# A change to a kernel

A Trainium2 kernel in raw Bass. Each change is traced through the code before it is run; then its result is given, and at the end why.

## The inputs

The reference program's inputs, by name, type and shape:

~~~text
L0_attn_x: float32 [4, 2048, 256]
L0_attn_Wqkv: float32 [768, 256]
L0_attn_bqkv: float32 [768]
L0_attn_Wpre: float32 [16, 16]
L0_attn_Wpost: float32 [16, 16]
L0_attn_Wout: float32 [256, 256]
L0_attn_bout: float32 [256]
L0_ffn_ln_gamma: float32 [256]
L0_ffn_ln_beta: float32 [256]
L0_ffn_mu: float32 [256, 16, 16]
L0_ffn_scale: float32 [1]
L0_ffn_w1: float32 [16, 256, 64]
L0_ffn_b1: float32 [16, 64]
L0_ffn_w2: float32 [16, 64, 256]
L0_ffn_b2: float32 [16, 256]
~~~

## The kernel

This version passes the check below. Parts that the changes do not touch are left out, as marked.

~~~python
from contextlib import ExitStack
import math
import concourse.bass as bass
from concourse import mybir
import numpy as np
F32 = mybir.dt.float32
F32R = mybir.dt.float32r
F16 = mybir.dt.float16
I32 = mybir.dt.int32
ALU = mybir.AluOpType
ACT = mybir.ActivationFunctionType
X = mybir.AxisListType.X
P = 128
B, N, DIM = 4, 2048, 256
H, HD = 16, 16
HALF = HD // 2
KT = DIM // P
QI = P // H
HQ = QI // 2
HP = P // 2
TI = 16
NIT = N // (TI * QI)
TG = 8
# ... lines 24 to 26 left out
CW = N // NC
# ... lines 28 to 32 left out
GQ = H // 4
E, S, HID = 16, 16, 64
ES = E * S
# ... lines 36 to 41 left out
SSCALE = 1.0 / (ASCALE * KSCALE)
LN_EPS = 1e-5
NORM_EPS2 = 1e-24
# ... lines 45 to 55 stand in the diff
    with ctx:
        def sb(name, shape, dt=F32):
            return ctx.enter_context(nc.sbuf_tensor(name, shape, dt))
        def sem(name):
            return ctx.enter_context(nc.semaphore(name))
# ... lines 61 to 72 left out
        at = sb("at", [P, KT, P])
# ... lines 74 to 85 left out
        wout_s = sb("wout_s", [P, GQ, DIM])
# ... lines 87 to 103 left out
        ot = sb("ot", [P, GQ, P])
        xr = sb("xr", [P, DIM])
        xb = sb("xb", [P, DIM])
        t1 = sb("t1", [P, DIM])
# ... lines 108 to 111 left out
        lg = sb("lg", [P, ES])
        ew = sb("ew", [P, ES])
        cT = sb("cT", [P, KT, P])
        colmax = sb("colmax", [P, ES])
# ... lines 116 to 125 left out
        es_ = sb("es_", [P, 1])
        er = sb("er", [P, 1])
# ... lines 128 to 146 left out
        XN = part(JT * (DIM + 1)).rearrange("p (r d) -> p r d", r=JT)
        LG = pr[:, :, :].rearrange("p a n -> p (a n)").rearrange("p (r e) -> p r e", r=JT)
        CT = part(JT * ES).rearrange("p (r e) -> p r e", r=JT)
# ... lines 150 to 153 left out
        SO = part(KT * DIM).rearrange("p (k d) -> p k d", k=KT)
# ... lines 155 to 163 left out
        psS = ctx.enter_context(nc.psum_tensor("psS", [P, NC, CW], F32))
        psP = ctx.enter_context(nc.psum_tensor("psP", [P, 2, CW], F32))
        psO = ctx.enter_context(nc.psum_tensor("psO", [P, CW], F32))
        psM = ctx.enter_context(nc.psum_tensor("psM", [P, CW], F32))
# ... lines 168 to 176 left out
        s_vc = sem("s_vc")
        s_vh = sem("s_vh")
        s_vl = sem("s_vl")
# ... lines 180 to 185 stand in the diff
        s_mx = sem("s_mx")
        s_exp = sem("s_exp")
        s_nb = sem("s_nb")
# ... lines 189 to 201 left out
        s_mh = sem("s_mh")
        s_ml = sem("s_ml")
        s_F = sem("s_F")
        s_oc = sem("s_oc")
        s_xr = sem("s_xr")
        s_xb = sem("s_xb")
        s_y = sem("s_y")
        s_dv = sem("s_dv")
        s_nw = sem("s_nw")
        s_t1 = sem("s_t1")
# ... lines 212 to 223 left out
        s_CTc = sem("s_CTc")
        s_st = sem("s_st")
        s_ld = sem("s_ld")
        s_ldc = sem("s_ldc")
        s_mp = sem("s_mp")
        s_md = sem("s_md")
# ... lines 230 to 236 stand in the diff
        CONSTS = [(wpre_s[:, :], wpre), (wpost_s[0:HP, :], wpost_2), (wpost_s[HP:P, :], wpost_2),
                  (imask_s[0:HP, :], imask_2), (imask_s[HP:P, :], imask_2), (bqk_s[:, :], bqk),
                  (bv_s[:, :], bv), (wout_s[:, :, :], wout), (bout_s[:, :], bout),
# ... lines 240 to 247 left out
        LEAD = TG - 1
        NW = 8 * NEWTON + 1
# ... lines 250 to 261 left out
        def _(sp):
# ... lines 263 to 275 left out
            for b in range(B):
# ... lines 277 to 279 left out
                def row_load(r):
                    R = b * NIT + r
                    sp.wait_ge(s_xb, R + 1)
                    sp.dma_start(xr[:, :], x[b][r]).then_inc(s_xr, 16)
                def row_stores(r):
                    R = b * NIT + r
                    sp.wait_ge(s_x1, R + 1)
                    sp.dma_start(d_x1[b][r], x1[:, :]).then_inc(s_st, 16)
                    sp.wait_ge(s_xn, R + 1)
                    sp.dma_start(d_xn[b][r], xn[:, :]).then_inc(s_st, 16)
                    sp.wait_ge(s_Lc, R + 1)
# ... lines 291 to 300 stand in the diff
                sp.dma_start(w1_s, w1).then_inc(s_ld, 16)
                sp.dma_start(w2_s, w2).then_inc(s_ld, 16)
                sp.wait_ge(s_st, (b + 1) * (64 * NIT) - 64 + 1)
# ... lines 304 to 314 left out
                sp.dma_start(X1[:, last, :], x1[:, :]).then_inc(s_st, 16)
                sp.wait_ge(s_xn, R + 1)
                sp.dma_start(XN[:, last, 0:DIM], xn[:, :]).then_inc(s_st, 16)
                sp.wait_ge(s_Lc, R + 1)
                sp.dma_start(LG[:, last, :], lg[:, :]).then_inc(s_st, 16)
                sp.wait_ge(s_CTc, R + 1 + 1)
                sp.dma_start(CT[:, last, :], cT[:, :, :].rearrange("p k n -> p (k n)")).then_inc(s_st, 16)
# ... lines 322 to 325 left out
                for q in range(4):
                    sp.wait_ge(s_md, b * MD + MD_OUT + q + 1)
                    sp.dma_start(out[b][4 * q:4 * q + 4].rearrange("r p d -> p r d"),
                                 X1[:, 4 * q:4 * q + 4, :]).then_inc(s_out, 16)
            sp.wait_ge(s_out, B * 64 + 1)
            sp.wait_ge(s_w, (B + 1) * 64)
        @block.gpsimd
        def _(g):
# ... lines 334 to 338 left out
            with g.Fori(0, B) as b:
                for c in range(NC):
# ... lines 341 to 355 left out
                    g.tensor_tensor(Q[:, 1, n], tc, td, ALU.add).then_inc(s_rq, 1)
# ... lines 357 to 370 left out
                def mixq_high(it, t):
# ... lines 372 to 374 left out
                    g.tensor_copy(AH[:, t % TG, :, :], at[:, :, :]).then_inc(s_A, 1)
                def mixq_low(it, t):
                    T = (b * NIT + it) * TI + t
                    g.wait_ge(s_A, T * 4 + 3 + 1)
                    g.tensor_tensor(AL[:, t % TG, :, :], at[:, :, :], AH[:, t % TG, :, :],
                                    ALU.subtract).then_inc(s_A, 1)
                def add_bias(r):
                    R = b * NIT + r
                    g.wait_ge(s_xr, R * 16 + 16)
                    g.wait_ge(s_t1, R + 1)
                    g.tensor_tensor(xb[:, :], xr[:, :], bout_s[:, :], ALU.add).then_inc(s_xb, 1)
                def newton(r, n0, n1, v, y, z, last):
                    R = b * NIT + r
                    for n in range(n0, n1):
                        g.wait_ge(s_nw, R * NW + n + 1)
                        m = (n - 4 * NEWTON) % 4 if n >= 4 * NEWTON else n % 4
                        if n == last:
                            g.tensor_tensor(z, y, scale_s[:, :], ALU.mult).then_inc(s_nw, 1)
                        elif m == 0:
                            g.tensor_tensor(z, y, y, ALU.mult).then_inc(s_nw, 1)
                        elif m == 1:
                            g.tensor_tensor(z, z, v, ALU.mult).then_inc(s_nw, 1)
                        elif m == 2:
                            apart(g)
                            g.tensor_scalar(z, z, -0.5, 1.5, ALU.mult, ALU.add).then_inc(s_nw, 1)
# ... lines 400 to 425 stand in the diff
                        g.wait_ge(s_D, (T - 1) * 2 + 1)
                    g.tensor_tensor(pl[:, t % 2, NL:N], pr[:, t % 2, NL:N], ph[:, t % 2, NL:N],
                                    ALU.subtract).then_inc(s_plg, 1)
# ... lines 429 to 433 left out
                def total(T, t):
# ... lines 435 to 439 left out
                    g.tensor_tensor(tot[:, p:p + 1], ws[:, p, 0:1], ws[:, p, 1:2], ALU.add).then_inc(s_tot, 1)
# ... lines 441 to 455 left out
                    apart(g)
                    g.tensor_copy(rh[:, t % 4, :, :], rp[:, :, :]).then_inc(s_rh, 1)
                def post_low(T, t):
# ... lines 459 to 465 stand in the diff
                    if one:
                        lower_bound(T - 1, t_1)
                    if live:
# ... lines 469 to 475 stand in the diff
                    if live:
                        mixq_high(it, t + LEAD)
                    if one:
                        post_high(T - 1, t_1, first and t < 5)
                    if live:
# ... lines 481 to 505 stand in the diff
                g.drain()
        @block.scalar
        def _(a):
            barrier(a, 1)
            with a.Fori(0, B) as b:
                for c in range(NC):
                    if c >= 2:
                        a.wait_ge(s_rq, b * (6 * NC) + 6 * (c - 1))
                    for f in range(2):
                        a.wait_ge(s_qk, b * (4 * NC) + 4 * c + 2 + f + 1)
                        a.activation(raw[c % 2][:, f, :], psS[:, f, :], ACT.Identity,
                                     bias=bqk_s[:, f:f + 1]).then_inc(s_raw, 1)
                    if c == 0:
                        a.wait_ge(s_out, b * 64 + 1)
# ... lines 520 to 527 left out
                def bound(T, t, h):
                    p = t % 2
                    a.wait_ge(s_mx, T * 2 + h + 1 + 1)
                    a.activation(nb[:, p, h:h + 1], top[:, p, h:h + 1], ACT.Copy, bias=LIFT * math.log(2.0),
                                 scale=-SSCALE).then_inc(s_nb, 1)
# ... lines 533 to 544 left out
                def factor(T, t, early):
# ... lines 546 to 549 left out
                    a.activation(ff[:, p, :], nb[:, p, :], ACT.Exp, bias=nm[:, p:p + 1], scale=-1.0).then_inc(s_f, 1)
                def mixed_high(T, t, c, Gd):
# ... lines 552 to 556 left out
                    a.activation(PT[:, hf * JH:(hf + 1) * JH, :, 0, i0:i0 + HQ],
                                 psP[:, ih, :].rearrange("p (j g i) -> p j g i", j=JH, g=H),
                                 ACT.Copy, scale=MDROP).then_inc(s_mh, 1)
# ... lines 560 to 565 left out
                def turn(r):
                    R = b * NIT + r
                    a.wait_ge(s_xuT, R + 1)
                    a.activation(xuT[:, :, :], psM[:, 0:DIM].rearrange("p (k n) -> p k n", k=KT),
                                 ACT.Copy).then_inc(s_xuTc, 1)
                def weigh(r):
                    R = b * NIT + r
                    a.wait_ge(s_nrm, R + 1)
                    a.activation(ew[:, :], lg[:, :], ACT.Exp, bias=nrm[:, 0:1], scale=1.0,
                                 accum_out=es_[:, 0:1]).then_inc(s_E, 1)
                def store_c(r):
                    R = b * NIT + r
# ... lines 578 to 584 stand in the diff
                    def mixed(c):
                        if not (first and t < 2):
                            mixed_high(T - 2, (t - 2) % TI, c, G + (t - 2) // TG)
                    mixed(0)
                    mixed(1)
                    if live:
                        bound(T, t, 0)
                        exps(T, t, 0, early)
                        highs(T, t, 0, early)
                    mixed(2)
                    mixed(3)
                    if live:
                        bound(T, t, 1)
# ... lines 598 to 616 stand in the diff
                for q in range(4):
                    a.wait_ge(s_md, b * MD + MD_SUB + q + 1)
                    v = LG[:, 4 * q:4 * q + 4, :]
                    a.activation(v, v, ACT.Exp).then_inc(s_ma, 1)
                a.wait_ge(s_md, b * MD + MD_HZ)
                for e2 in range(2):
                    rows = slice(e2 * HID, (e2 + 1) * HID)
                    a.activation(HDg[rows, :, e2 * S:(e2 + 1) * S], HB[rows, :, :], ACT.Gelu)\
# ... lines 625 to 627 left out
        def _(v):
            v.wait_ge(s_const, 16 * len(CONSTS))
            v.tensor_scalar(wout_s[:, :, :], wout_s[:, :, :], 1.0 / PSCALE, None, ALU.mult).then_inc(s_setup, 1)
# ... lines 631 to 644 left out
            v.tensor_scalar(mv_, psM[:, 0:ES], NORM_EPS2, None, ALU.max).then_inc(s_setup, 1)
# ... lines 646 to 661 left out
            with v.Fori(0, B) as b:
                v.memset(colmax[:, :], LOW).then_inc(s_dv, 1)
                for c in range(NC):
# ... lines 665 to 668 left out
                    for f, (q0, q1), bias in ((0, (kc0, ks0), b0), (1, (ks1, kc1), b1_)):
                        v.wait_ge(s_qk, b * (4 * NC) + 4 * c + f + 1)
                        for dst, tab in (((q0, cos_s), (q1, sin_s)), ((q0, sin_s), (q1, cos_s)))[f]:
                            v.scalar_tensor_tensor(out=dst, in0=psS[:, 2 + f, :], scalar=bias, in1=tab[:, n_],
                                                   op0=ALU.add, op1=ALU.mult).then_inc(s_kp, 1)
                    v.wait_ge(s_kp, b * (4 * NC) + 4 * c + 4)
                    v.tensor_tensor(kr0, kc0, ks1, ALU.subtract).then_inc(s_rk, 1)
                    v.tensor_tensor(kr1, ks0, kc1, ALU.add).then_inc(s_rk, 1)
                    for h in range(2):
                        n_v = b * (2 * NC) + 2 * c + h
                        v.wait_ge(s_v, n_v + 1)
                        v.tensor_tensor(vb[h].rearrange("p j g d -> p j (g d)"),
                                        psP[:, h, :].rearrange("p (j d) -> p j d", j=2),
                                        bv_s[:, :].unsqueeze(1).broadcast_to([P, 2, DIM]),
                                        ALU.add).then_inc(s_vc, 1)
# ... lines 684 to 696 left out
                def mixed_low(T, t, c):
                    v.wait_ge(s_mh, T * NC + c + 1 + 1)
# ... lines 699 to 701 left out
                    v.scalar_tensor_tensor(out=PT[:, js, :, 1, i0:i0 + HQ],
                                           in0=psP[:, ih, :].rearrange("p (j g i) -> p j g i", j=JH, g=H),
                                           scalar=MDROP, in1=PT[:, js, :, 0, i0:i0 + HQ],
                                           op0=ALU.mult, op1=ALU.subtract).then_inc(s_ml, 1)
                def out_copy(Gd, half, R):
                    v.wait_ge(s_F, (Gd + 1) * NC + NC)
                    v.wait_ge(s_y, R + 1)
                    v.tensor_reduce(ot[:, :, half * GI:(half + 1) * GI],
                                    psO[:, :].rearrange("p (q s i) -> p q i s", q=GQ, s=2), X,
                                    ALU.add).then_inc(s_oc, 1)
                def recip(T, t):
                    p = t % 2
                    v.wait_ge(s_tot, T + 1 + 1)
                    v.reciprocal(rc[:, p:p + 1], tot[:, p:p + 1]).then_inc(s_rec, 1)
                def low(T, t, h, early):
                    cs = (slice(0, N2), slice(N2, NL))[h]
                    v.wait_ge(s_ph, T * 2 + h + 1 + 1)
                    if not early:
# ... lines 720 to 727 stand in the diff
                def after(R, step):
                    v.wait_ge(s_dv, R * DV + STEPS.index(step) + 1 + b + 1)
                def residual(r):
# ... lines 731 to 737 stand in the diff
                    done(v.bn_stats(st[:, :], t1[:, :]))
                def aggr(r):
                    R = b * NIT + r
                    after(R, "stats")
                    apart(v)
                    done(v.bn_aggr(mv[:, :], st[:, :]))
                def variances(r):
                    R = b * NIT + r
                    after(R, "aggr")
                    done(v.tensor_scalar(vr[:, 0:1], mv[:, 1:2], LN_EPS, None, ALU.add))
                    done(v.tensor_scalar(vr[:, 1:2], mv[:, 1:2], 1.0 + LN_EPS, LN_EPS * LN_EPS,
                                         ALU.mult, ALU.add))
                def halve1(r):
                    R = b * NIT + r
                    after(R, "var2")
                    done(v.tensor_scalar(ir[:, :], vr[:, :].bitcast(I32), 1, None, ALU.logical_shift_right))
                def seed1(r):
                    R = b * NIT + r
                    after(R, "half1")
                    v.tensor_scalar(yr[:, :].bitcast(I32), ir[:, :], -1.0, MAGIC, ALU.mult, ALU.add).then_inc(s_seed, 1)
                def centre(r):
                    done(v.scalar_tensor_tensor(out=t2[:, :], in0=t1[:, :], scalar=mv[:, 0:1], in1=gamma_s[:, :],
                                                op0=ALU.subtract, op1=ALU.mult))
                def norm1(r):
                    R = b * NIT + r
                    v.wait_ge(s_nw, R * NW + 4 * NEWTON + 1)
                    v.wait_ge(s_st, R * 64 + 1)
                    v.tensor_scalar(x1[:, :], t1[:, :], mv[:, 0:1], yr[:, 0:1],
                                    ALU.subtract, ALU.mult).then_inc(s_x1, 1)
                def norm2(r):
                    R = b * NIT + r
                    after(R, "centre")
                    v.scalar_tensor_tensor(out=xn[:, :], in0=t2[:, :], scalar=yr[:, 1:2], in1=beta_s[:, :],
                                           op0=ALU.mult, op1=ALU.add).then_inc(s_xn, 1)
                    v.sem_inc(s_dv, 1)
                def squares(r):
                    R = b * NIT + r
                    v.wait_ge(s_xn, R + 1)
                    done(v.tensor_tensor_reduce(out=t2[:, :], in0=xn[:, :], in1=xn[:, :], scale=1.0,
                                                scalar=0.0, op0=ALU.mult, op1=ALU.add,
                                                accum_out=tt[:, 0:1]))
                def bound(r):
                    R = b * NIT + r
                    after(R, "squares")
                    done(v.tensor_scalar(vq[:, :], tt[:, 0:1], NORM_EPS2, None, ALU.max))
                def halve2(r):
                    R = b * NIT + r
                    after(R, "var3")
                    done(v.tensor_scalar(iq[:, :], vq[:, :].bitcast(I32), 1, None, ALU.logical_shift_right))
                def seed2(r):
                    R = b * NIT + r
                    after(R, "half2")
                    v.tensor_scalar(yq[:, :].bitcast(I32), iq[:, :], -1.0, MAGIC, ALU.mult, ALU.add).then_inc(s_sq, 1)
                def keep(r):
                    R = b * NIT + r
                    v.wait_ge(s_L, R + 1)
                    v.wait_ge(s_nw, R * NW + NW + 1)
                    v.tensor_scalar(lg[:, :], psM[:, 0:ES], zq[:, 0:1], None, ALU.mult).then_inc(s_Lc, 1)
                def row_max(r):
                    R = b * NIT + r
# ... lines 798 to 857 stand in the diff
                    t_1, t_2 = (t - 1) % TI, (t - 2) % TI
                    if live:
# ... lines 860 to 890 stand in the diff
                    step(NIT - 1)
                m0 = b * MD
                v.wait_ge(s_mp, b * MP + MP_MAXT)
                v.tensor_reduce(cm, psM[:, 0:ES].rearrange("p (k n) -> p k n", k=KT), X, ALU.max).then_inc(s_md, 1)
# ... lines 895 to 898 left out
                v.tensor_copy(MB, psM[:, 0:ES]).then_inc(s_md, 1)
                v.wait_ge(s_md, m0 + MD_MB)
                v.wait_ge(s_ld, b * 96 + 96)
                v.wait_ge(s_st, (b + 1) * (64 * NIT) + 1)
# ... lines 903 to 908 left out
                v.reciprocal(rslot, psS[:, 0:2, DIM:DIM + 1].rearrange("p k a -> p (k a)")).then_inc(s_md, 1)
# ... lines 910 to 915 left out
                v.tensor_tensor(HB, psS[:, 3, 0:EP * S].rearrange("p (a s) -> p a s", a=EP),
                                b1_s.unsqueeze(2).broadcast_to([P, EP, S]), ALU.add).then_inc(s_md, 1)
                v.memset(HDg, 0.0).then_inc(s_md, 1)
                v.wait_ge(s_mp, b * MP + MP_SO)
                v.tensor_tensor(SO, psP[:, :, 0:DIM], b2_s, ALU.add).then_inc(s_md, 1)
                v.wait_ge(s_ldc, b * 32 + 32)
                for r in range(JT):
                    v.wait_ge(s_mp, b * MP + MP_SO + r + 1)
                    v.tensor_tensor(X1[:, r, :], psS[:, r % 4, 0:DIM], X1[:, r, :], ALU.add).then_inc(s_md, 1)
# ... lines 925 to 949 left out
                for r in range(JT):
                    done = v.tensor_scalar(X1[:, r, :], X1[:, r, :], mv2[:, r, 0:1], ya[:, r:r + 1],
# ... lines 952 to 955 left out
        def _(pe):
            pe.wait_ge(s_setup, 7)
            for k in range(KT):
                mm = pe.matmul(psM[:, 0:ES], ones[:, :], big[:, k * ES:(k + 1) * ES], start=k == 0, stop=k == KT - 1)
            mm.then_inc(s_setup, 1)
            barrier(pe, 1)
            with pe.Fori(0, B) as b:
                pe.wait_ge(s_w, b * 64 + 64)
                for c in range(NC):
                    xc = xT_s[c % 2]
                    pe.wait_ge(s_xT[c % 2], b * (8 * NC) + 16 * (c // 2) + 16)
                    for f in (2, 3, 0, 1):
# ... lines 968 to 972 left out
                        for k in range(KT):
                            mm = pe.matmul(psS[:, f, :], wqk_s[:, k, f * P:(f + 1) * P], xc[:, k, :],
                                           start=k == 0, stop=k == KT - 1)
                        mm.then_inc(s_qk, 1)
                    for h in range(2):
                        if c >= 1:
                            pe.wait_ge(s_vc, b * (2 * NC) + 2 * (c - 1) + h + 1)
                        for j in range(2):
                            for k in range(KT):
                                j0 = (2 * h + j) * P
                                mm = pe.matmul(psP[:, h, j * DIM:(j + 1) * DIM], xc[:, k, j0:j0 + P],
# ... lines 984 to 989 left out
                def scores(T, t, c, fresh):
# ... lines 991 to 996 left out
                    for A_, K_ in ((AH, KH), (AL, KH), (AH, KL)):
                        for k in range(KT):
                            mm = pe.matmul(psS[:, c, :], A_[:, k8, k, :], K_[:, k, c * CW:(c + 1) * CW],
                                           start=n == 0, stop=n == 5)
                            n += 1
                    mm.then_inc(s_S, 1)
                def turn(T, t, hf, fresh):
                    if hf == 0:
                        pe.wait_ge(s_rl, T + 1 + 1)
                        pe.wait_ge(s_pl, T * 2 + 1 + 1)
                    else:
                        pe.wait_ge(s_pl, T * 2 + 2 + 1)
                        pe.wait_ge(s_plg, T + 1 + 1)
                    if not fresh:
                        pe.wait_ge(s_ml, T * NC + 2 * hf + 1)
                    for j in range(JH):
                        cs = slice((hf * JH + j) * P, (hf * JH + j + 1) * P)
                        for n, (p_, r_) in enumerate(((ph, rh), (ph, rl), (pl, rh))):
                            for ih in range(2):
                                rows = slice(ih * HP, (ih + 1) * HP)
                                mm = pe.matmul(psP[:, ih, j * HP:(j + 1) * HP], p_[rows, t % 2, cs],
                                               r_[rows, t % 4, hf, :], start=n == 0, stop=n == 2,
                                               tile_position=(ih * HP, 0))
                    mm.then_inc(s_D, 1)
                def output(Tn, Gd, pieces):
                    if 0 in pieces:
                        pe.wait_ge(s_oc, Gd + 1)
                    for c in pieces:
                        pe.wait_ge(s_ml, Tn * NC - NC + c // 2 * 2 + 2 + 1)
                        for j in range(c * JC, (c + 1) * JC):
                            for q in range(GQ):
                                for w in range(4):
                                    g_ = 4 * q + w
                                    mm = pe.matmul(psO[32 * w:32 * w + 32, q * P:(q + 1) * P],
                                                   V[:, j, g_, :, :], PT[:, j, g_, :, :],
                                                   start=j == 0 and q == 0, stop=j == JT - 1,
                                                   skip_group_check=True, tile_position=(0, 32 * w))
                        mm.then_inc(s_F, 1)
# ... lines 1035 to 1047 stand in the diff
                def logits(r):
                    R = b * NIT + r
                    pe.wait_ge(s_xuTc, R + 1)
                    for k in range(KT):
                        mm = pe.matmul(psM[:, 0:ES], xuT[:, k, :], mu_s[:, k, :], start=k == 0, stop=k == KT - 1)
                    mm.then_inc(s_L, 1)
                def turn_c(r):
                    R = b * NIT + r
                    pe.wait_ge(s_C, R + 1)
# ... lines 1057 to 1063 stand in the diff
                    fresh = first and t == 2
                    def pieces(*which):
                        if t % TG == 2 and not (first and t < TG):
                            output(T - 2, (b * NIT + it) * 2 + t // TG - 1, which)
                    if live:
                        scores(T, t, 0, first and t < 1)
                    pieces(0)
                    if live:
                        scores(T, t, 1, first and t < 1)
# ... lines 1073 to 1103 stand in the diff
                for k in range(KT):
                    mm = pe.transpose(psM[:, k * P:(k + 1) * P], colmax[:, k * P:(k + 1) * P], ident[:, :])
                mm.then_inc(s_mp, 1)
                pe.wait_ge(s_md, b * MD + MD_DG)
                for k in range(KT):
                    mm = pe.matmul(psM[:, k * P:(k + 1) * P], ones[:, :], dg[:, k, :], start=True, stop=True)
                mm.then_inc(s_mp, 1)
                for r in range(JT):
                    if r % 4 == 0:
                        pe.wait_ge(s_ma, b * MA + r // 4 + 1)
                    for k in range(KT):
                        mm = pe.matmul(psS[:, k, 0:DIM + 1], LG[:, r, k * P:(k + 1) * P], XN[:, r, :],
                                       start=r == 0, stop=r == JT - 1)
                mm.then_inc(s_mp, 1)
                pe.wait_ge(s_md, b * MD + MD_SI)
                for k in range(KT):
                    for h in range(KT):
                        o0 = h * ES + k * P
                        mm = pe.transpose(psS[:, 2, o0:o0 + P], si[:, k, h * P:(h + 1) * P], ident[:, :])
                mm.then_inc(s_mp, 1)
                pe.wait_ge(s_md, b * MD + MD_SIT)
                for e in range(E):
                    e2, a_ = e % 2, e // 2
                    for k in range(KT):
                        mm = pe.matmul(psS[e2 * HID:(e2 + 1) * HID, 3, a_ * S:(a_ + 1) * S],
                                       w1_s[:, k, e, :], siT[:, k, e * S:(e + 1) * S],
                                       start=k == 0, stop=k == KT - 1)
                mm.then_inc(s_mp, 1)
                pe.wait_ge(s_ma, b * MA + MA)
                for a_ in range(EP):
                    w = a_ % 4
                    mm = pe.matmul(psP[32 * w:32 * w + 32, a_ // 4, 0:DIM], HDg[:, a_, :], w2_s[:, a_, :],
                                   start=True, stop=True)
                mm.then_inc(s_mp, 1)
                pe.wait_ge(s_md, b * MD + MD_SO)
                pe.wait_ge(s_ldc, b * 32 + 32)
                for r in range(JT):
                    if r >= 4:
                        pe.wait_ge(s_md, b * MD + MD_ROW + 2 * (r - 4) + 1)
                    for k in range(KT):
                        mm = pe.matmul(psS[:, r % 4, 0:DIM], CT[:, r, k * P:(k + 1) * P], SO[:, k, :],
                                       start=k == 0, stop=k == KT - 1)
                    mm.then_inc(s_mp, 1)
# ... lines 1147 to 1155 left out
def kernel(**inputs):
# ... lines 1157 to 1161 left out
    rows = np.concatenate([order, order + HALF, DIM + order, DIM + order + HALF])
# ... lines 1163 to 1190 left out
~~~

## The check

Each version is built for the chip and then run in the instruction-level simulator with its race detector on. The run must end, and the outputs must be finite and agree with the reference within bounds. A version can fail by a data race, a semaphore race, a deadlock, NaN or inf, wrong values, a read of memory that it has not written, or a refusal by the build. The simulator fills memory that was never written with NaN and refuses most reads of bytes that still belong to an earlier tile. The race detector takes semaphore waits and drains, with what follows from them, as order. Queue order serves between TensorE's matmuls and transposes, except in the row-tile case below; on another engine it does not order a compute instruction's write after an earlier compute instruction's read, whatever the distance. It also counts as data races, when nothing orders them, two engines on one PSUM bank and 32-partition quadrant, reads included; two matmuls from different row tiles of one tiling mode into one bank and quadrant; and two Pool instructions in which different Q7 cores both read or both write the same 16 partitions, the cores being counted from each operand's start partition. A wait on an engine's compute instruction covers its earlier compute instructions. Most reads of SBUF or PSUM bytes last written under another tensor's name are refused, padding included.

## Change 1, to the kernel above

~~~diff
--- before.py
+++ after.py
@@ -45,11 +45,17 @@
 MAGIC = 1597463007.0
 LOW = -3.0e38
 NEWTON = 3
-PE_SLOT = dict(y=3, turn_u=11, logits=12, turn_c=15)
-ACT_SLOT = dict(turn_u=11, weigh=13, turn_c=15)
-DVE_SLOT = dict(residual=4, stats=4, seed1=5, centre=6, norm1=8, norm2=8, squares=8, seed2=9,
-                keep=12, weigh=13, combine=14)
-POOL_SLOT = dict(bias=1, root1=6, root2=10)
+FIRST = dict(bias=1, y=3, residual=10, root1=(11, 4))
+LATER = dict(norm=2, root2=(3, 4), turn_u=4, logits=5, keep=10, weigh=11, combine=12, turn_c=13)
+LATER_END = dict(norm=2, root2=(3, 2), turn_u=5, logits=5, keep=6, weigh=6, combine=7, turn_c=7)
+WHOLE = dict(bias=1, y=3, residual=4, root1=(6, 2), norm=9, root2=(10, 2), turn_u=11, logits=12, keep=12,
+             weigh=13, combine=14, turn_c=15)
+def in_work(it):
+    if it == NIT:
+        return []
+    if it == NIT - 1:
+        return [(it - 2, LATER_END), (it - 1, WHOLE)]
+    return [(r, at) for r, at in ((it - 2, LATER), (it - 1, FIRST)) if r >= 0]
 def seq_layer(nc, x, xT, wqk, wv, bqk, bv, wpre, wpost, imask, wout, bout, gamma, beta, mu, scale,
               w1, b1, w2, b2, cos_t, sin_t, ident_d, out):
     ctx = ExitStack()
@@ -180,6 +186,7 @@
         s_rk = sem("s_rk")
         s_kh = sem("s_kh")
         s_rq = sem("s_rq")
+        s_er = sem("s_er")
         s_kp = sem("s_kp")
         s_A = sem("s_A")
         s_S = sem("s_S")
@@ -230,7 +237,7 @@
         s_ma = sem("s_ma")
         s_out = sem("s_out")
         FROM_ONE = [s_A, s_nb, s_nm, s_ws, s_f, s_tot, s_rec, s_r0, s_rp, s_rh, s_rl, s_pl, s_plg, s_D, s_F, s_y, s_mx, s_exp, s_ph,
-                    s_mh, s_ml, s_oc, s_CTc, s_t1, s_xb, s_st, s_nw, s_out]
+                    s_mh, s_ml, s_oc, s_CTc, s_t1, s_xb, s_st, s_nw, s_out, s_er]
         block = ctx.enter_context(nc.Block())
         wpost_2 = wpost.rearrange("(p two) g -> p two g", two=2)[:, 0, :]
         imask_2 = imask.rearrange("(p two) i -> p two i", two=2)[:, 0, :]
@@ -291,10 +298,10 @@
                     sp.dma_start(d_lg[b][r], lg[:, :]).then_inc(s_st, 16)
                     sp.wait_ge(s_CTc, R + 1 + 1)
                     sp.dma_start(d_ct[b][r], cT[:, :, :]).then_inc(s_st, 16)
+                row_load(0)
                 with sp.Fori(0, NIT - 1) as r:
-                    row_load(r)
+                    row_load(r + 1)
                     row_stores(r)
-                row_load(NIT - 1)
                 tiles = (b + 1) * (NIT * TI)
                 last = NIT - 1
                 sp.wait_ge(s_A, tiles * 4 + 1)
@@ -400,26 +407,28 @@
                         else:
                             g.tensor_tensor(y, y, z, ALU.mult).then_inc(s_nw, 1)
                 def root1(r, n0, n1):
-                    if n0 == 0:
+                    if n0 == 0 < n1:
                         g.wait_ge(s_seed, b * NIT + r + 1)
                     newton(r, n0, n1, vr[:, :], yr[:, :], zr[:, :], -1)
                 def root2(r, n0, n1):
-                    if n0 == 0:
+                    if n0 == 0 < n1:
                         g.wait_ge(s_sq, b * NIT + r + 1)
                     newton(r, 4 * NEWTON + n0, 4 * NEWTON + n1, vq[:, :], yq[:, :], zq[:, :], NW - 1)
-                def roots(t, r, place):
-                    if r is None:
-                        return
-                    k = t - POOL_SLOT["root1"]
-                    if 0 <= k < 2:
-                        a0, a1 = ((0, 2), (2, 3), (3, 5), (5, 6))[place]
-                        root1(r, 6 * k + a0, 6 * k + a1)
-                    k = t - POOL_SLOT["root2"]
-                    if 0 <= k < 2:
-                        a0, a1 = ((0, 2), (2, 3), (3, 5), (5, 6))[place]
-                        root2(r, 6 * k + a0, 6 * k + a1)
-                        if k == 1 and place == 3:
-                            root2(r, 12, 13)
+                def roots(it, t, place):
+                    for r, at in in_work(it):
+                        for root, key in ((root1, "root1"), (root2, "root2")):
+                            if key not in at:
+                                continue
+                            t0, slots = at[key]
+                            k = t - t0
+                            if not 0 <= k < slots:
+                                continue
+                            n = 4 * NEWTON // slots
+                            cuts = ((0, 2, 3, 5, 6), (0, 1, 1, 2, 3))[slots == 4]
+                            a0, a1 = cuts[place], cuts[place + 1]
+                            root(r, n * k + a0, n * k + a1)
+                            if key == "root2" and k == slots - 1 and place == 3:
+                                root2(r, 4 * NEWTON, 4 * NEWTON + 1)
                 def low(T, t, early):
                     g.wait_ge(s_ph, T * 2 + 2 + 1)
                     if not early:
@@ -459,7 +468,7 @@
                     g.wait_ge(s_rh, T + 1 + 1)
                     g.tensor_tensor(rl[:, t % 4, :, :], rp[:, :, :], rh[:, t % 4, :, :],
                                     ALU.subtract).then_inc(s_rl, 1)
-                def slot(it, t, first, work, live=True):
+                def slot(it, t, first, live=True):
                     T = (b * NIT + it) * TI + t
                     one = not (first and t < 1)
                     t_1 = (t - 1) % TI
@@ -469,7 +478,7 @@
                         mixq(it, t + LEAD, first and t + LEAD < TG)
                     if one:
                         total(T - 1, t_1)
-                    roots(t, work, 0)
+                    roots(it, t, 0)
                     if one:
                         weights(T - 1, t_1)
                         post(T - 1, t_1)
@@ -481,25 +490,22 @@
                         mixq_low(it, t + LEAD)
                     if one:
                         post_low(T - 1, t_1)
-                    roots(t, work, 1)
+                    roots(it, t, 1)
                     if one:
                         low(T - 1, t_1, first and t < 3)
-                    roots(t, work, 2)
-                    if work is not None and t == POOL_SLOT["bias"]:
-                        add_bias(work)
-                    roots(t, work, 3)
+                    roots(it, t, 2)
+                    for r, at in in_work(it):
+                        if t == at.get("bias"):
+                            add_bias(r)
+                    roots(it, t, 3)
                 for t in range(LEAD):
                     mixq(0, t, True)
                     mixq_high(0, t)
                     mixq_low(0, t)
-                for t in range(TI):
-                    slot(0, t, True, None)
-                for it in range(1, NIT - 1):
+                for it in range(NIT):
                     for t in range(TI):
-                        slot(it, t, False, it - 1)
-                for t in range(TI):
-                    slot(NIT - 1, t, False, NIT - 2, t + LEAD < TI)
-                slot(NIT, 0, False, None, False)
+                        slot(it, t, it == 0, it < NIT - 1 or t + LEAD < TI)
+                slot(NIT, 0, False, False)
                 add_bias(NIT - 1)
                 root1(NIT - 1, 0, 4 * NEWTON)
                 root2(NIT - 1, 0, 4 * NEWTON + 1)
@@ -578,7 +584,7 @@
                     a.wait_ge(s_CT, R + 1)
                     a.activation(cT[:, :, :], psM[:, 0:ES].rearrange("p (k n) -> p k n", k=KT),
                                  ACT.Copy).then_inc(s_CTc, 1)
-                def slot(it, t, first, work, live=True):
+                def slot(it, t, first, live=True):
                     T = (b * NIT + it) * TI + t
                     G = (b * NIT + it) * 2
                     early = first and t < 2
@@ -598,19 +604,18 @@
                         exps(T, t, 1, early)
                         highs(T, t, 1, early)
                         factor(T, t, early)
-                    if work is not None and t == ACT_SLOT["turn_u"]:
-                        turn(work)
-                    if work is not None and t == ACT_SLOT["weigh"]:
-                        weigh(work)
-                    if work is not None and t == ACT_SLOT["turn_c"]:
-                        store_c(work)
-                for t in range(TI):
-                    slot(0, t, True, None)
-                for it in range(1, NIT):
+                    for r, at in in_work(it):
+                        if t == at.get("turn_u"):
+                            turn(r)
+                        if t == at.get("weigh"):
+                            weigh(r)
+                        if t == at.get("turn_c"):
+                            store_c(r)
+                for it in range(NIT):
                     for t in range(TI):
-                        slot(it, t, False, it - 1)
-                slot(NIT, 0, False, None, False)
-                slot(NIT, 1, False, None, False)
+                        slot(it, t, it == 0)
+                slot(NIT, 0, False, False)
+                slot(NIT, 1, False, False)
                 turn(NIT - 1)
                 weigh(NIT - 1)
                 store_c(NIT - 1)
@@ -720,8 +725,7 @@
                         v.wait_ge(s_D, (T - 2) * 2 + h + 1 + 1)
                     v.tensor_tensor(pl[:, t % 2, cs], pr[:, t % 2, cs], ph[:, t % 2, cs], ALU.subtract)\
                         .then_inc(s_pl, 1)
-                STEPS = ("stats", "aggr", "var1", "var2", "half1", "centre", "norm2", "squares", "var3", "half2",
-                         "column", "recip")
+                STEPS = ("stats", "aggr", "var1", "var2", "half1", "centre", "norm2", "squares", "var3", "half2")
                 DV = len(STEPS)
                 def done(ins):
                     ins.then_inc(s_dv, 1)
@@ -731,7 +735,7 @@
                     R = b * NIT + r
                     v.wait_ge(s_y, R + 1 + 1)
                     v.wait_ge(s_xb, R + 1 + 1)
-                    v.tensor_tensor(t1[:, :], psM[:, 0:DIM], xb[:, :], ALU.add).then_inc(s_t1, 1)
+                    v.tensor_tensor(t1[:, :], psM[:, DIM:2 * DIM], xb[:, :], ALU.add).then_inc(s_t1, 1)
                 def stats(r):
                     R = b * NIT + r
                     v.wait_ge(s_t1, R + 1 + 1)
@@ -798,60 +802,53 @@
                     v.wait_ge(s_Lc, R + 1)
                     v.tensor_reduce(nrm[:, 0:1], lg[:, :], X, ALU.max, negate=True).then_inc(s_nrm, 1)
                 def column(r):
-                    done(v.tensor_tensor(colmax[:, :], colmax[:, :], lg[:, :], ALU.max))
+                    v.tensor_tensor(colmax[:, :], colmax[:, :], lg[:, :], ALU.max).then_inc(s_er, 1)
                 def esum(r):
                     R = b * NIT + r
                     v.wait_ge(s_E, R + 1)
-                    done(v.reciprocal(er[:, 0:1], es_[:, 0:1]))
+                    v.reciprocal(er[:, 0:1], es_[:, 0:1]).then_inc(s_er, 1)
                 def combine(r):
                     R = b * NIT + r
-                    after(R, "recip")
+                    v.wait_ge(s_er, R * 2 + 2 + 1)
                     v.tensor_scalar(ew[:, :], ew[:, :], er[:, 0:1], None, ALU.mult).then_inc(s_C, 1)
-                def rows(t, r, place):
-                    if r is None:
-                        return
-                    D_ = DVE_SLOT
-                    if place == 0:
-                        if t == D_["seed1"]:
-                            variances(r)
-                    elif place == 1:
-                        if t == D_["residual"]:
-                            residual(r)
-                        if t == D_["norm1"]:
-                            norm1(r)
-                        if t == D_["weigh"]:
-                            row_max(r)
-                        if t == D_["combine"]:
-                            esum(r)
-                        if t == D_["seed2"]:
-                            bound(r)
-                        if t == D_["centre"]:
-                            centre(r)
-                    elif place == 2:
-                        if t == D_["stats"]:
-                            stats(r)
-                        if t == D_["seed1"]:
-                            halve1(r)
-                        if t == D_["norm2"]:
-                            norm2(r)
-                        if t == D_["weigh"]:
-                            column(r)
-                        if t == D_["combine"]:
-                            combine(r)
-                        if t == D_["seed2"]:
-                            halve2(r)
-                    elif place == 3:
-                        if t == D_["keep"]:
-                            keep(r)
-                        if t == D_["seed1"]:
-                            seed1(r)
-                        if t == D_["squares"]:
-                            squares(r)
-                        if t == D_["seed2"]:
-                            seed2(r)
-                        if t == D_["stats"]:
-                            aggr(r)
-                def slot(it, t, first, work, live=True):
+                def rows(it, t, place):
+                    for r, at in in_work(it):
+                        if place == 0:
+                            if t == at.get("norm"):
+                                norm1(r)
+                                norm2(r)
+                            if t == at.get("keep"):
+                                keep(r)
+                            if t == at.get("residual"):
+                                residual(r)
+                        elif place == 1:
+                            if t == at.get("norm"):
+                                squares(r)
+                            if t == at.get("keep"):
+                                row_max(r)
+                            if t == at.get("residual"):
+                                stats(r)
+                            if t == at.get("combine"):
+                                esum(r)
+                        elif place == 2:
+                            if t == at.get("norm"):
+                                bound(r)
+                                halve2(r)
+                            if t == at.get("keep"):
+                                column(r)
+                            if t == at.get("residual"):
+                                aggr(r)
+                                variances(r)
+                            if t == at.get("combine"):
+                                combine(r)
+                        elif place == 3:
+                            if t == at.get("norm"):
+                                seed2(r)
+                            if t == at.get("residual"):
+                                halve1(r)
+                                seed1(r)
+                                centre(r)
+                def slot(it, t, first, live=True):
                     T = (b * NIT + it) * TI + t
                     two = not (first and t < 2)
                     one = not (first and t < 1) and (live or t < 1)
@@ -860,31 +857,29 @@
                         half_max(T, t, 0)
                     if one:
                         recip(T - 1, t_1)
-                    rows(t, work, 0)
+                    rows(it, t, 0)
                     if t % TG == 3 and not (first and t < TG):
                         out_copy((b * NIT + it) * 2 + t // TG - 1, (t // TG + 1) % 2, b * NIT + it - (1 if t < TG else 0))
                     if two:
                         mixed_low(T - 2, t_2, 0)
                         mixed_low(T - 2, t_2, 1)
-                    rows(t, work, 1)
+                    rows(it, t, 1)
                     if one:
                         low(T - 1, t_1, 1, first and t < 3)
                     if live:
                         half_max(T, t, 1)
-                    rows(t, work, 2)
+                    rows(it, t, 2)
                     if two:
                         mixed_low(T - 2, t_2, 2)
                         mixed_low(T - 2, t_2, 3)
                     if live:
                         low(T, t, 0, first and t < 2)
-                    rows(t, work, 3)
-                for t in range(TI):
-                    slot(0, t, True, None)
-                for it in range(1, NIT):
+                    rows(it, t, 3)
+                for it in range(NIT):
                     for t in range(TI):
-                        slot(it, t, False, it - 1)
-                slot(NIT, 0, False, None, False)
-                slot(NIT, 1, False, None, False)
+                        slot(it, t, it == 0)
+                slot(NIT, 0, False, False)
+                slot(NIT, 1, False, False)
                 out_copy((b + 1) * (NIT * 2) - 1, 1, b * NIT + NIT - 1)
                 for step in (residual, stats, aggr, variances, halve1, seed1, centre, norm1, norm2, squares, bound,
                              halve2, seed2, keep, row_max, column, esum, combine):
@@ -1035,13 +1030,14 @@
                 def y(r):
                     R = b * NIT + r
                     pe.wait_ge(s_oc, R * 2 + 2 + 1)
-                    pe.wait_ge(s_CTc, R + 1)
+                    pe.wait_ge(s_t1, R + 1)
                     for q in range(GQ):
-                        mm = pe.matmul(psM[:, 0:DIM], ot[:, q, :], wout_s[:, q, :], start=q == 0, stop=q == GQ - 1)
+                        mm = pe.matmul(psM[:, DIM:2 * DIM], ot[:, q, :], wout_s[:, q, :], start=q == 0, stop=q == GQ - 1)
                     mm.then_inc(s_y, 1)
                 def turn_u(r):
                     R = b * NIT + r
                     pe.wait_ge(s_xn, R + 1)
+                    pe.wait_ge(s_CTc, R + 1)
                     for k in range(KT):
                         mm = pe.transpose(psM[:, k * P:(k + 1) * P], xn[:, k * P:(k + 1) * P], ident[:, :])
                     mm.then_inc(s_xuT, 1)
@@ -1057,7 +1053,7 @@
                     for k in range(KT):
                         mm = pe.transpose(psM[:, k * P:(k + 1) * P], ew[:, k * P:(k + 1) * P], ident[:, :])
                     mm.then_inc(s_CT, 1)
-                def slot(it, t, first, work, live=True):
+                def slot(it, t, first, live=True):
                     T = (b * NIT + it) * TI + t
                     two = not (first and t < 2)
                     t_2 = (t - 2) % TI
@@ -1073,31 +1069,35 @@
                     pieces(1)
                     if two:
                         turn(T - 2, t_2, 0, fresh)
-                    if work is not None and t == PE_SLOT["turn_u"]:
-                        turn_u(work)
+                    for r, at in in_work(it):
+                        if t == at.get("turn_u"):
+                            if at is LATER_END:
+                                pe.wait_ge(s_t1, b * NIT + r + 1 + 1 + 1)
+                            turn_u(r)
                     if live:
                         scores(T, t, 2, first and t < 1)
                     pieces(2)
                     if live:
                         scores(T, t, 3, first and t < 1)
                     pieces(3)
-                    if work is not None and t == PE_SLOT["logits"]:
-                        logits(work)
+                    for r, at in in_work(it):
+                        if t == at.get("logits"):
+                            logits(r)
                     if two:
                         turn(T - 2, t_2, 1, False)
-                    if work is not None and t == PE_SLOT["y"]:
-                        y(work)
-                    if work is not None and t == PE_SLOT["turn_c"]:
-                        turn_c(work)
-                for t in range(TI):
-                    slot(0, t, True, None)
-                for it in range(1, NIT):
+                    for r, at in in_work(it):
+                        if t == at.get("y"):
+                            y(r)
+                        if t == at.get("turn_c"):
+                            turn_c(r)
+                for it in range(NIT):
                     for t in range(TI):
-                        slot(it, t, False, it - 1)
-                slot(NIT, 0, False, None, False)
-                slot(NIT, 1, False, None, False)
+                        slot(it, t, it == 0)
+                slot(NIT, 0, False, False)
+                slot(NIT, 1, False, False)
                 Tl = (b * NIT + NIT) * TI
                 output(Tl, (b + 1) * (NIT * 2) - 1, range(NC))
+                pe.wait_ge(s_CTc, (b + 1) * NIT)
                 for work in (y, turn_u, logits, turn_c):
                     work(NIT - 1)
                 pe.wait_ge(s_CTc, (b + 1) * NIT + 1)
~~~

### Trace

1. Hunks in diff order.
- Slot dicts become FIRST, LATER, LATER_END and WHOLE, selected by `in_work(it)`.
- A new semaphore `s_er` is added and put in FROM_ONE.
- SP: `row_load(0)` is hoisted; the loop loads `r + 1`, then stores `r`.
- Pool: `roots(it, t, place)` with 2- or 4-slot cuts; `add_bias` is placed by `in_work`.
- ACT: turn, weigh and store_c are placed by `in_work`, still at the slot end.
- DVE: STEPS loses column and recip (10 left, now on `s_er`); `residual` reads `psM[:, DIM:2 * DIM]`; `rows` is regrouped.
- PE: `y` writes `psM[:, DIM:2 * DIM]` and waits `s_t1` instead of `s_CTc`; `turn_u` gains the `s_CTc` wait; a LATER_END `s_t1` wait and a tail `s_CTc` wait are added.

2. Schedule by hand. NIT = 2048/(16*8) = 16.
- it=0: nothing.
- it=1: (0, FIRST).
- it=2: (0, LATER), (1, FIRST).
- it=14: (12, LATER), (13, FIRST).
- it=15: (13, LATER_END), (14, WHOLE).
- Row 15 runs in the tail.
Every row gets each step once, in row order.

3. `s_er`: column and esum each add one, in that order, on DVE. combine waits `R * 2 + 2 + 1`; with the initial one, row 0 waits for 3, which is both increments. That same wait covers the colmax write before the next row's column. The counts agree.

4. `s_dv`: does any row interleave its ten steps with another's? Row r does stats, aggr, var1, var2, half1, centre at slot 10, then norm2, squares, var3, half2 at slot 2 of the next iteration, before row r+1's stats. At it=15, row 13 normalises at slot 2 and row 14's residual is at slot 4. `norm2` waits on centre before `v.sem_inc(s_dv, 1)`, so no count is filled early.

5. `s_nw`: NW = 25. With four slots n = 3, and cuts 0,1,1,2,3 give 0..1, none, 1..2, 2..3 at the four places. k = 3 ends at 12, and the extra 12..13 closes the root. Row order is root1(r), root2(r), root1(r+1), so the count is monotone. `n0 == 0 < n1` keeps the seed wait only where an instruction is issued.

6. SP: `row_load(r + 1)` waits for add_bias(r), which is in iteration r+1 slot 1. row_stores(r-1) ends with store_c(r-1) at iteration r+1 slot 13, after which xr for r+1 loads in time for iteration r+2 slot 1. No cycle arises there.

7. psM is one tensor, and PE, ACT and DVE all use it. Is residual(it-1) at slot 10 ordered with turn_u and logits of it-2? On DVE `keep(r)` for it-2 comes first in place 0 and waits `s_L`, so those PE writes are finished, and the ACT read between them too. turn_c at 13 waits `s_C`, from combine, which follows residual. In it=15, turn_u(13) waits `s_t1` at b*16+16, which is residual(14).

8. Does `y` lack order after store_c of the older row, its `s_CTc` wait being gone? In iteration it+1 slot 3, PE has run `turn(T-2, t_2, 0)`, which waits `s_pl`. DVE's low waited `s_ph`, made by ACT's highs of slot 1, after store_c at slot 13 of the previous iteration. That chain orders the bank. Each group in psM is contiguous on PE and closed before the next, so `y`'s `start` breaks no open accumulation group.

9. Now each PE wait inside a slot against the other queues. LATER: turn_u 4, logits 5. WHOLE: turn_u 11, logits 12. LATER_END: `turn_u=5, logits=5`, both in one slot. Does ACT's evacuation fit between them?
PE slot 5 of it=15 issues: scores 0, scores 1, `turn(T - 2, t_2, 0, fresh)`, `turn_u(13)`, scores 2, scores 3, `logits(13)`, then `turn(T - 2, t_2, 1, False)`.
`logits` begins with `pe.wait_ge(s_xuTc, R + 1)`. `s_xuTc` is raised only by ACT's `turn(r)`.

10. ACT slot 5 issues mixed(0), mixed(1), bound/exps/highs for h=0, `mixed(2)`, `mixed(3)`, then bound, exps, highs for h=1, factor, and only then `turn(r)` for `t == at.get("turn_u")`. `mixed(2)` is `mixed_high(T - 2, 3, 2, ...)`, the evacuation of psP into the hf=1 half of PT. psP's hf=1 content is what PE's `turn(T - 2, 3, 1)` writes, ending in `mm.then_inc(s_D, 1)`. The wait lines of `mixed_high` (552 to 556) are left out, but c=2 must follow that PE group: PE's hf=1 turn itself waits `s_ml` at `T * NC + 2 * hf + 1`, i.e. mixed_low 0 and 1, which confirms that c=2,3 belong to hf=1.

11. The cycle: PE logits(13) waits for ACT turn(13). ACT turn(13) stands behind ACT mixed(2) in a strict-FIFO queue. mixed(2) waits for PE turn(T-2, hf=1), which PE issues after logits(13). The Trainium skill's TensorE page says matmuls start and complete in program order, so PE cannot pass the blocked one. `two` holds at it=15, so the hf=1 turn is really there. The finding holds for b = 0 on any schedule.

12. Do other slots share the fault? LATER and WHOLE put logits one slot later, where ACT's turn needs only the previous slot's PE work; both run free. LATER_END `turn_c=7` with `combine=7`: combine sits at DVE place 2, needing scores 2 and 3 and the hf=0 turn, all earlier in PE slot 7; turn_c is last in the slot. `keep=6` with `weigh=6`: weigh is at the ACT slot end, after row_max at place 1. Neither closes a loop.

13. Weighing: the bank sharing in psM, the semaphore counts and the row-buffer lifetimes all hold. The one fault is the cycle between PE and ACT in slot 5 of the last iteration of the first batch, met on every schedule, with no earlier race found. The forecast is a hang there, resting on the unseen `s_D` wait in `mixed_high`; were that wait absent, the evacuation would be unordered instead.

Verdict before the run: it deadlocks (chance of passing: 4 in 100).

### Result

The version deadlocked.

~~~text
DeadlockException: Deadlock detected!
simulate(): machine quiescent with 16 timeline(s) still parked — deadlock:
  Core 0: PE waits for ACT, ACT waits for PE.
  The program has branches, so an instruction said to be still to come may never run.
  Core 0: PE is stuck at I-83691 (Matmult, kernel.py:1048): s_xuTc (Sem151) is 13 and must be >= 14. ACT I-17699 (Activation, kernel.py:575) adds 1 on each pass of its loop, and ACT is stuck in that loop at I-26062; 15 more instructions would add to it.
  Core 0: ACT is stuck at I-26062 (Activation, kernel.py:563): s_D (Sem135) is 488 and must be >= 489. PE I-39515 (Matmult, kernel.py:1012) adds 1 on each pass of its loop, and PE is stuck in that loop at I-83691; 511 more instructions would add to it.
  Core 0: DVE is stuck at I-38282 (TensorScalarPtr, kernel.py:707): s_mh (Sem136) is 975 and must be >= 976. ACT I-16311 (Activation, kernel.py:563) adds 1 on each pass of its loop, and ACT is stuck in that loop at I-26062; 1023 mo
~~~

## Trying a fix

Steps 9 to 11 hold. PE's `s_xuTc` 13 of 14 is `logits(13)`; ACT's `s_D` 488 of 489 is `mixed(2)` for T-2 = 243, behind `logits=5` in PE slot 5. Moving `turn_u` to 4, as LATER does, supplies the missing slot and leaves `keep` untouched.

~~~diff
--- before.py
+++ after.py
@@ -48,5 +48,5 @@
 FIRST = dict(bias=1, y=3, residual=10, root1=(11, 4))
 LATER = dict(norm=2, root2=(3, 4), turn_u=4, logits=5, keep=10, weigh=11, combine=12, turn_c=13)
-LATER_END = dict(norm=2, root2=(3, 2), turn_u=5, logits=5, keep=6, weigh=6, combine=7, turn_c=7)
+LATER_END = dict(norm=2, root2=(3, 2), turn_u=4, logits=5, keep=6, weigh=6, combine=7, turn_c=7)
 WHOLE = dict(bias=1, y=3, residual=4, root1=(6, 2), norm=9, root2=(10, 2), turn_u=11, logits=12, keep=12,
              weigh=13, combine=14, turn_c=15)
~~~

ACT now reaches `turn(13)` at the end of slot 4, needing only PE work ahead of `logits(13)`. The new risk is the `s_t1` wait in PE slot 4: `residual(14)` runs at place 0, after `y(14)` of slot 3 and scores 0 and 1, so no cycle appears and the bank stays ordered. No count moves. A race hidden behind the hang, perhaps around `y` without its `s_CTc` wait, is the remaining doubt. Chance of passing: 84 in 100.

The patched version passed the check.

The run confirms that `turn_u=4` removes the cycle, with the rest of the change kept; the patched version was not run on a chip. It cures the fault: ACT's `turn(13)` now ends slot 4, and the PE work it stands behind is issued before `logits(13)` in slot 5. The price is an earlier wait on PE: the `s_t1` wait for `residual(14)` now stands before scores 2 and 3 of slot 4. Another place, untried, is `logits=6` beside `keep=6`, as `WHOLE` pairs them at 12.

## Why change 1 failed

The rule comes from the code's waits and the Trainium skill's queue order: matmuls start in program order and ScalarE is strict FIFO. In a round trip from PE to ACT and back, PE may not wait for ACT's part ahead of PE work that ACT awaits before that part. A chip would therefore hang too (not run). Before the change, `turn_u=11` and `logits=12` kept the two apart, so the hf=1 turn of slot 11, which ACT awaits before its `turn`, was issued before `logits`.

The trace in hindsight. Steps 9 to 11 decided it, with the right cause. Step 10 rested on the left-out wait in `mixed_high`, and the result settles that doubt: ACT stops there on `s_D`. It also ends step 13's alternative, an unordered evacuation. The failing run stopped before it could test the other closures (semaphore counts, psM sharing, row buffers) to the end; the patched version, which keeps that code, passed the check.

To carry over. When work on two in-order engines is moved to new slots, write out each engine's issue order within the slot. In a hand-off to the other engine and back, as from `turn_u` to `logits`, the wait for the return must not stand ahead of an instruction that the other engine awaits before its part. The sending instruction may stand ahead of it, as `turn_u` does in the patched slot 4.
